# A change to a kernel

A Trainium2 kernel in raw Bass. Each change is traced through the code before it is run; then its result is given, and at the end why.

## The inputs

From the reference program:

~~~python
kernel_name = 'mk_dlrm_tower_d1_rec_r8_d0b268'
~~~

The reference program's inputs, by name, type and shape:

~~~text
dense_ctx: float32 [512, 16]
ids: int32 [512, 39]
tbl_0: float32 [125000, 16]
tbl_1: float32 [1250, 16]
tbl_2: float32 [1000, 16]
tbl_3: float32 [125000, 16]
tbl_4: float32 [1000, 16]
tbl_5: float32 [1250, 16]
tbl_6: float32 [1250, 16]
tbl_7: float32 [125000, 16]
tbl_8: float32 [1000, 16]
tbl_9: float32 [125000, 16]
tbl_10: float32 [1000, 16]
tbl_11: float32 [12500, 16]
tbl_12: float32 [1000, 16]
tbl_13: float32 [1000, 16]
tbl_14: float32 [12500, 16]
tbl_15: float32 [12500, 16]
tbl_16: float32 [125000, 16]
tbl_17: float32 [12500, 16]
tbl_18: float32 [12500, 16]
tbl_19: float32 [1000, 16]
tbl_20: float32 [125000, 16]
tbl_21: float32 [1000, 16]
tbl_22: float32 [125000, 16]
tbl_23: float32 [125000, 16]
tbl_24: float32 [1000, 16]
tbl_25: float32 [1000, 16]
tbl_26: float32 [1000, 16]
tbl_27: float32 [12500, 16]
tbl_28: float32 [125000, 16]
tbl_29: float32 [12500, 16]
tbl_30: float32 [1000, 16]
tbl_31: float32 [1000, 16]
tbl_32: float32 [12500, 16]
tbl_33: float32 [1250, 16]
tbl_34: float32 [125000, 16]
tbl_35: float32 [12500, 16]
tbl_36: float32 [125000, 16]
tbl_37: float32 [1250, 16]
tbl_38: float32 [1250, 16]
W_top1: float32 [272, 512]
b_top1: float32 [512]
W_top2: float32 [512, 256]
b_top2: float32 [256]
W_top3: float32 [256, 1]
L0_rec_W0: float32 [1521, 128]
L0_rec_W1: float32 [4992, 128]
~~~

## The kernel

This version passes the check below.

~~~python
from contextlib import ExitStack
import concourse.bass as bass
from concourse import mybir
F32 = mybir.dt.float32
F32R = mybir.dt.float32r
BF16 = mybir.dt.bfloat16
I32 = mybir.dt.int32
ALU = mybir.AluOpType
ACT = mybir.ActivationFunctionType
BATCH, FIELDS, DIM, MAPS = 512, 39, 16, 128
DENSE, HID1, HID2 = 16, 512, 256
H1, H2 = HID1 // 128, HID2 // 128
TILE = 128
TILES = BATCH // TILE
SHIFTS = FIELDS // 2 + 1
PER_PASS = 3
ROWS = PER_PASS * FIELDS
PASSES = -(-SHIFTS // PER_PASS)
LAST_ROWS = (SHIFTS - PER_PASS * (PASSES - 1)) * FIELDS
UNITS = 4
UNIT_B = TILE // UNITS
UNIT = UNIT_B * DIM
PART_D = DIM // UNITS
CHUNK = 128 // DIM
UNIT_CHUNKS = UNIT_B // CHUNK
AUG = FIELDS + 1
SMALL_BLOCKS = 10
SMALL_COLS = SMALL_BLOCKS * DIM
PER_BANK = 512 // SMALL_COLS
SPLIT = ()
LAG = 4
BUFFERS = LAG + 1
SPLIT_AT = (30, 24, 21)
SUM_GROUP = 3
SUM_FROM = 11
def finish_steps(t):
    return ([("sum", t, m, 0) for m in range(0, FIELDS, SUM_GROUP)]
            + [("hidden", t, k, 0) for k in range(H1 + H2)] + [("y", t, 0, 0)])
def schedule():
    steps = [("split", 0, 0, 0)] + [("parts", 0, g, 0) for g in range(UNITS)]
    later = []
    passes = [(u, k) for u in range(UNITS) for k in range(PASSES)]
    finish = []
    todo = [(t, i) for t in range(TILES) for i in range(len(passes))]
    for at in range(len(todo) + LAG):
        if at < len(todo):
            t, i = todo[at]
            if t and i == 0:
                while at and prepared < t:
                    steps += [("split", t, 0, 0)] + [("parts", t, g, 0) for g in range(UNITS)]
                    prepared = t
            elif t + 1 < TILES and i == SPLIT_AT[t]:
                steps.append(("split", t + 1, 0, 0))
            elif t + 1 < TILES and i == SPLIT_AT[t] + 2:
                steps += [("parts", t + 1, g, 0) for g in range(UNITS)]
                prepared = t + 1
            if at == 0:
                prepared = 0
            steps.append(("rotate", t, *passes[i]))
            if t and i == SUM_FROM:
                finish = finish_steps(t - 1)
            if finish:
                steps.append(finish.pop(0))
        if later:
            steps += later.pop(0)
        if at >= LAG:
            t, i = todo[at - LAG]
            u, k = passes[i]
            steps.append(("contract", t, u, k))
            if k == PASSES - 1:
                own = range(u * UNIT_CHUNKS, (u + 1) * UNIT_CHUNKS)
                later = [[]] + [[("turn", t, c, 0)] * (c in own) + [("gram", t, c - 1, 0)] * (c - 1 in own)
                                for c in [*own, own[-1] + 1]]
    return steps + finish + sum(later, []) + finish_steps(TILES - 1)
STEPS = schedule()
class Fills:
    def __init__(self, banks):
        self.banks, self.number, self.of, self.before, self.last = banks, {}, {}, {}, {}
    def add(self, step, bank):
        self.before[step] = self.last.get(bank)
        self.last[bank] = self.number[step] = len(self.number)
        self.of[step] = self.banks[bank]
    def up_to(self, step):
        return self.number[step] + 1
def build(nc, ids, tables, small, first_ids, lane_block, W0_pairs, W0_mirror, W1, dense_t, W_top1, b_top1, W_top2, b_top2, W_top3,
          rotations, eye, same_row, out):
    n_small = small.shape[1] // SMALL_COLS
    n_picks = -(-n_small // PER_BANK)
    picks = [slice(g * PER_BANK, min((g + 1) * PER_BANK, n_small)) for g in range(n_picks)]
    ctx = ExitStack()
    with ctx:
        def sb(name, shape, dt=F32):
            return ctx.enter_context(nc.sbuf_tensor(name, shape, dt))
        def banks(name, n):
            return [ctx.enter_context(nc.psum_tensor(f"{name}{i}", [128, 512], F32)) for i in range(n)]
        def sem(name):
            return ctx.enter_context(nc.semaphore(name))
        ids_sb = sb("ids_sb", [TILE, TILES, FIELDS], I32)
        rot_f32 = sb("rot_f32", [ROWS, (1 + PASSES) * ROWS])
        rot = sb("rot", [ROWS, 1 + PASSES, ROWS], BF16)
        eye_sb = sb("eye_sb", [128, 128])
        eye_bf = sb("eye_bf", [128, 128], BF16)
        same_sb = sb("same_sb", [128, CHUNK])
        pair_w = sb("pair_w", [ROWS, PASSES, MAPS])
        mirror_w = sb("mirror_w", [ROWS, PASSES, MAPS])
        pair_hi = sb("pair_hi", [ROWS, PASSES, MAPS], F32R)
        pair_lo = sb("pair_lo", [ROWS, PASSES, MAPS], F32R)
        w1_sb = sb("w1_sb", [MAPS, FIELDS, MAPS])
        wt1 = sb("wt1", [128, 2, HID1])
        wt1_dense = sb("wt1_dense", [DENSE, HID1])
        wt2 = sb("wt2", [128, H1, HID2])
        wt3 = sb("wt3", [128, H2])
        bt1 = sb("bt1", [128, H1])
        bt2 = sb("bt2", [128, H2])
        dense_sb = sb("dense_sb", [DENSE, BATCH])
        emb = [sb(f"emb{i}", [TILE, FIELDS, DIM]) for i in range(2)]
        rest = sb("rest", [TILE, FIELDS, DIM])
        parts = sb("parts", [TILE, DIM, ROWS], BF16)
        parts_t = [sb(f"parts_t{i}", [ROWS, TILE, DIM], BF16) for i in range(2)]
        left = sb("left", [ROWS, TILE * DIM])
        prod = [sb(f"prod{i}", [ROWS, UNIT]) for i in range(BUFFERS)]
        prod_hi = [sb(f"prod_hi{i}", [ROWS, UNIT], F32R) for i in range(BUFFERS)]
        prod_lo = [sb(f"prod_lo{i}", [ROWS, UNIT], F32R) for i in range(BUFFERS)]
        x1 = sb("x1", [MAPS, TILE * DIM])
        turned = [sb(f"turned{i}", [128, MAPS + FIELDS]) for i in range(2)]
        blocks = [sb(f"blocks{i}", [128, CHUNK, AUG]) for i in range(2)]
        gram_flat = [sb(f"gram{i}", [MAPS, AUG * TILE]) for i in range(2)]
        gram = [g[:, :].rearrange("n (m b) -> n m b", b=TILE) for g in gram_flat]
        z2 = sb("z2", [MAPS, TILE])
        h1 = sb("h1", [128, H1, TILE])
        h2 = sb("h2", [128, H2, TILE])
        y_sb = sb("y_sb", [1, BATCH])
        lane_block_sb = sb("lane_block_sb", [128, 1 + SMALL_BLOCKS])
        block_id = sb("block_id", [TILE, n_small], I32)
        block_mask = sb("block_mask", [TILE, n_small, SMALL_BLOCKS])
        ids_cols, table_cols, pick_cols = n_small * TILE, n_small * SMALL_COLS, PER_BANK * SMALL_COLS
        one_hot = gram_flat[0][:, 0:ids_cols].rearrange("v (f b) -> v f b", b=TILE)
        lane_id = gram_flat[0][:, ids_cols:2 * ids_cols].bitcast(I32).rearrange("v (f b) -> v f b", b=TILE)
        small_sb = gram_flat[1][:, 0:table_cols].rearrange("v (f h d) -> v f h d", h=SMALL_BLOCKS, d=DIM)
        picked = [gram_flat[1][:, table_cols + i * pick_cols:table_cols + (i + 1) * pick_cols].rearrange(
            "b (f h d) -> b f h d", h=SMALL_BLOCKS, d=DIM) for i in range(2)]
        factors = Fills(banks("factors", 2))
        turns = Fills(banks("turns", 2))
        sums = Fills(banks("sums", 2))
        grams = Fills(banks("grams", 1))
        tops = Fills(banks("tops", 1))
        remainders, diagonals = {}, {}
        unit_bank = 0
        for s in STEPS:
            kind, t, i, k = s
            if kind == "rotate":
                factors.add(s, len(factors.number) % 2)
                if k in SPLIT:
                    remainders[s] = len(remainders)
            if kind == "turn":
                diagonals[s] = len(diagonals)
            if kind in ("parts", "turn") or (kind == "rotate" and k == 0):
                turns.add(s, len(turns.number) % 2)
            if kind == "contract" and k == 0:
                unit_bank = 1 - unit_bank
            if kind == "contract" and k == PASSES - 1:
                sums.add(s, unit_bank)
            if kind == "hidden":
                over = t == TILES - 1
                sums.add(s, i % 2 if over else 1 - unit_bank)
            if kind == "gram":
                grams.add(s, 0)
            if (kind == "sum" and i == 0) or kind == "y":
                tops.add(s, 0)
        ids_in, consts_in, pairs_in = sem("ids_in"), sem("consts_in"), sem("pairs_in")
        w1_in, top_in, out_written = sem("w1_in"), sem("top_in"), sem("out_written")
        TOP_IN = 7 * 16
        first_ids_in = sem("first_ids_in")
        small_in = [sem(f"small_in{g}") for g in range(n_picks)]
        one_hot_ready = sem("one_hot_ready")
        picks_full = sem("picks_full")
        gathered = [sem(f"gathered{i}") for i in range(2)]
        emb_read = sem("emb_read")
        own_step = sem("own_step")
        parts_ready = sem("parts_ready")
        consts_ready = sem("consts_ready")
        pair_w_ready = sem("pair_w_ready")
        factors_full, factors_out = sem("factors_full"), sem("factors_out")
        turns_full, turns_out = sem("turns_full"), sem("turns_out")
        sums_full, sums_out = sem("sums_full"), sem("sums_out")
        grams_full, grams_out = sem("grams_full"), sem("grams_out")
        tops_full, tops_out = sem("tops_full"), sem("tops_out")
        hi_ready = sem("hi_ready")
        lo_ready = sem("lo_ready")
        blocks_ready = sem("blocks_ready")
        block = ctx.enter_context(nc.Block())
        def unit(step):
            return slice(step[2] * UNIT, (step[2] + 1) * UNIT)
        def pass_rows(k):
            return slice(0, ROWS if k < PASSES - 1 else LAST_ROWS)
        def buffer(buffers, step):
            _, t, u, k = step
            return buffers[((t * UNITS + u) * PASSES + k) % BUFFERS]
        def pick_bank(g):
            return (factors.banks + turns.banks + sums.banks + grams.banks + tops.banks)[g]
        def batch_rows(t):
            return slice(t * TILE, (t + 1) * TILE)
        @block.sync
        def _(sp):
            sp.dma_start(ids_sb[:, :, :], ids.rearrange("(t p) f -> p t f", p=TILE)).then_inc(ids_in, 16)
            sp.dma_start(lane_block_sb[:, :], lane_block).then_inc(first_ids_in, 16)
            sp.dma_start(lane_id[:, :, :].rearrange("v f b -> v (f b)"),
                         first_ids.broadcast_to([128, n_small * TILE])).then_inc(first_ids_in, 16)
            sp.dma_start(rot_f32[:, :], rotations).then_inc(consts_in, 16)
            sp.dma_start(eye_sb[:, :], eye).then_inc(consts_in, 16)
            sp.dma_start(same_sb[:, :], same_row).then_inc(consts_in, 16)
            full = (PASSES - 1) * ROWS
            for dst, src in ((pair_w, W0_pairs), (mirror_w, W0_mirror)):
                sp.dma_start(dst[:, 0:PASSES - 1, :],
                             src[0:full, :].rearrange("(t p) o -> p t o", p=ROWS)).then_inc(pairs_in, 16)
                sp.dma_start(dst[0:LAST_ROWS, PASSES - 1, :], src[full:full + LAST_ROWS, :]).then_inc(pairs_in, 16)
            sp.dma_start(w1_sb[:, :, :], W1.rearrange("(m n) o -> n m o", n=MAPS)).then_inc(w1_in, 16)
            sp.dma_start(wt1[:, :, :], W_top1[0:2 * MAPS, :].rearrange("(k p) h -> p k h", p=128)).then_inc(top_in, 16)
            sp.dma_start(wt1_dense[:, :], W_top1[2 * MAPS:2 * MAPS + DENSE, :]).then_inc(top_in, 16)
            sp.dma_start(wt2[:, :, :], W_top2.rearrange("(k p) h -> p k h", p=128)).then_inc(top_in, 16)
            sp.dma_start(wt3[:, :], W_top3).then_inc(top_in, 16)
            sp.dma_start(bt1[:, :], b_top1).then_inc(top_in, 16)
            sp.dma_start(bt2[:, :], b_top2).then_inc(top_in, 16)
            sp.dma_start(dense_sb[:, :], dense_t).then_inc(top_in, 16)
            sp.wait_ge(tops_out, len(tops.number))
            sp.dma_start(out.rearrange("b one -> one b"), y_sb[:, :]).then_inc(out_written, 16)
            sp.wait_ge(out_written, 16)
        @block.gpsimd
        def _(pool):
            pool.wait_ge(ids_in, 16)
            for t in range(TILES):
                if t >= 2:
                    pool.wait_ge(emb_read, t - 1)
                for f in range(n_small if t == 0 else 0, FIELDS):
                    nc.gpsimd.indirect_dma_start(
                        emb[t % 2][:, f, :], None, tables[f],
                        bass.IndirectOffsetOnAxis(ap=ids_sb[:, t, f:f + 1], axis=0)).then_inc(gathered[t % 2], 16)
        @block.vector
        def _(dve):
            own = 0
            def then_wait(ins):
                nonlocal own
                own += 1
                ins.then_inc(own_step, 1)
                dve.wait_ge(own_step, own)
            dve.wait_ge(first_ids_in, 32)
            for g, fs in enumerate(picks):
                then_wait(nc.vector.tensor_scalar(lane_id[:, fs, :], lane_id[:, fs, :], 127, None, ALU.bitwise_and))
                nc.vector.tensor_scalar(one_hot[:, fs, :], lane_id[:, fs, :], lane_block_sb[:, 0:1], None,
                                        ALU.is_equal).then_inc(one_hot_ready, 1)
            dve.wait_ge(ids_in, 16)
            then_wait(nc.vector.tensor_scalar(block_id[:, :], ids_sb[:, 0, 0:n_small], 7, None, ALU.logical_shift_right))
            then_wait(nc.vector.tensor_tensor(
                block_mask[:, :, :], block_id[:, :].unsqueeze(2).to_broadcast([TILE, n_small, SMALL_BLOCKS]),
                lane_block_sb[:, 1:].unsqueeze(1).to_broadcast([TILE, n_small, SMALL_BLOCKS]), ALU.is_equal))
            for g, fs in enumerate(picks):
                n = fs.stop - fs.start
                dve.wait_ge(picks_full, g + 1)
                then_wait(nc.vector.tensor_tensor(
                    picked[g % 2][:, 0:n, :, :],
                    pick_bank(g)[:, 0:n * SMALL_COLS].rearrange("b (f h d) -> b f h d", f=n, h=SMALL_BLOCKS),
                    block_mask[:, fs, :].unsqueeze(3).to_broadcast([TILE, n, SMALL_BLOCKS, DIM]), ALU.mult))
                then_wait(nc.vector.tensor_reduce(emb[0][:, fs, :], picked[g % 2][:, 0:n, :, :].rearrange("b f h d -> b f d h"),
                                                  mybir.AxisListType.X, ALU.add))
            dve.wait_ge(consts_in, 48)
            nc.vector.tensor_copy(rot[:, :, :], rot_f32[:, :].rearrange("p (k q) -> p k q", q=ROWS)).then_inc(consts_ready, 1)
            nc.vector.tensor_copy(eye_bf[:, :], eye_sb[:, :]).then_inc(consts_ready, 1)
            for buf in blocks:
                nc.vector.tensor_copy(buf[:, :, FIELDS:AUG].rearrange("p c one -> p (c one)"), same_sb[:, :]).then_inc(consts_ready, 1)
            dve.wait_ge(pairs_in, 64)
            for k in range(PASSES):
                rows = pass_rows(k)
                then_wait(nc.vector.tensor_tensor(pair_w[rows, k, :], pair_w[rows, k, :], mirror_w[rows, k, :], ALU.add))
                if k == 0:
                    then_wait(nc.vector.tensor_scalar(pair_w[0:FIELDS, 0, :], pair_w[0:FIELDS, 0, :], 0.5, None, ALU.mult))
                if k in SPLIT:
                    then_wait(nc.vector.tensor_copy(pair_hi[rows, k, :], pair_w[rows, k, :]))
                    then_wait(nc.vector.tensor_tensor(pair_lo[rows, k, :], pair_w[rows, k, :],
                                                      pair_hi[rows, k, :].bitcast(F32), ALU.subtract))
            dve.sem_inc(pair_w_ready, 1)
            def split_embeddings(t):
                source = emb[t % 2][:, :, :]
                high, mid, low = (parts[:, :, i * FIELDS:(i + 1) * FIELDS].rearrange("b d m -> b m d")
                                  for i in range(3))
                by_dma = (t // 2 + 1) * FIELDS - (n_small if t % 2 == 0 else 0)
                dve.wait_ge(gathered[t % 2], 16 * by_dma)
                then_wait(nc.vector.tensor_copy(high, source))
                then_wait(nc.vector.tensor_tensor(rest[:, :, :], source, high, ALU.subtract))
                dve.sem_inc(emb_read, 1)
                then_wait(nc.vector.tensor_copy(mid, rest[:, :, :]))
                nc.vector.tensor_tensor(low, rest[:, :, :], mid, ALU.subtract).then_inc(parts_ready, 1)
            def multiply_pairs(s):
                _, t, u, k = s
                rows = pass_rows(k)
                if k == 0:
                    dve.wait_ge(turns_out, turns.up_to(s))
                dve.wait_ge(factors_full, factors.up_to(s))
                nc.vector.tensor_tensor(buffer(prod, s)[rows, :], left[rows, unit(s)],
                                        factors.of[s][rows, :], ALU.mult).then_inc(factors_out, 1)
            def take_remainder(s):
                rows = pass_rows(s[3])
                dve.wait_ge(hi_ready, remainders[s] + 1)
                nc.vector.tensor_tensor(buffer(prod_lo, s)[rows, :], buffer(prod, s)[rows, :],
                                        buffer(prod_hi, s)[rows, :].bitcast(F32), ALU.subtract).then_inc(lo_ready, 1)
            def spread_fields(s):
                c = s[2]
                dve.wait_ge(turns_out, turns.up_to(s))
                fields = turned[c % 2][:, MAPS:MAPS + FIELDS]
                nc.vector.tensor_tensor(blocks[c % 2][:, :, 0:FIELDS],
                                        fields.unsqueeze(1).to_broadcast([128, CHUNK, FIELDS]),
                                        same_sb[:, :].unsqueeze(2).to_broadcast([128, CHUNK, FIELDS]),
                                        ALU.mult).then_inc(blocks_ready, 1)
            rotations_done = [s for s in STEPS if s[0] == "rotate"]
            product = None
            for s in STEPS:
                kind, t, i, k = s
                if kind == "split":
                    split_embeddings(t)
                if kind == "rotate":
                    multiply_pairs(s)
                    if product:
                        take_remainder(product)
                    product = s if k in SPLIT else None
                    if product and s == rotations_done[-1]:
                        take_remainder(product)
                if kind == "turn":
                    spread_fields(s)
        @block.scalar
        def _(act):
            for g, fs in enumerate(picks):
                act.dma_start(small_sb[:, fs, :, :].rearrange("v f h d -> v (f h d)"),
                              small[:, fs.start * SMALL_COLS:fs.stop * SMALL_COLS]).then_inc(small_in[g], 16)
            for s in STEPS:
                kind, t, i, k = s
                if kind == "parts":
                    act.wait_ge(turns_full, turns.up_to(s))
                    nc.scalar.copy(parts_t[t % 2][:, :, i * PART_D:(i + 1) * PART_D].rearrange("q b d -> q d b"),
                                   turns.of[s][0:ROWS, 0:PART_D * TILE // 2].bitcast(BF16).rearrange(
                                       "q (d b) -> q d b", b=TILE)).then_inc(turns_out, 1)
                if kind == "rotate" and k == 0:
                    act.wait_ge(turns_full, turns.up_to(s))
                    nc.scalar.copy(left[:, unit(s)], turns.of[s][0:ROWS, :]).then_inc(turns_out, 1)
                if kind == "rotate" and k in SPLIT:
                    act.wait_ge(factors_out, factors.up_to(s))
                    nc.scalar.copy(buffer(prod_hi, s)[pass_rows(k), :], buffer(prod, s)[pass_rows(k), :]).then_inc(hi_ready, 1)
                if kind == "contract" and k == PASSES - 1:
                    act.wait_ge(sums_full, sums.up_to(s))
                    nc.scalar.copy(x1[:, unit(s)], sums.of[s][:, :]).then_inc(sums_out, 1)
                if kind == "turn":
                    act.wait_ge(turns_full, turns.up_to(s))
                    nc.scalar.copy(turned[i % 2][:, :], turns.of[s][:, 0:MAPS + FIELDS]).then_inc(turns_out, 1)
                if kind == "gram":
                    act.wait_ge(grams_full, grams.up_to(s))
                    nc.scalar.copy(gram[t % 2][:, :, i * CHUNK:(i + 1) * CHUNK],
                                   grams.of[s][:, 0:CHUNK * AUG].rearrange("n (b m) -> n m b", m=AUG)).then_inc(grams_out, 1)
                if kind == "sum" and i + SUM_GROUP >= FIELDS:
                    first = (kind, t, 0, 0)
                    act.wait_ge(tops_full, tops.up_to(first))
                    nc.scalar.copy(z2[:, :], tops.of[first][:, 0:TILE]).then_inc(tops_out, 1)
                if kind == "hidden":
                    h, bias, n = (h1, bt1, i) if i < H1 else (h2, bt2, i - H1)
                    act.wait_ge(top_in, TOP_IN)
                    act.wait_ge(sums_full, sums.up_to(s))
                    nc.scalar.activation(h[:, n, :], sums.of[s][:, 0:TILE], ACT.Relu, bias=bias[:, n:n + 1]).then_inc(sums_out, 1)
                if kind == "y":
                    act.wait_ge(tops_full, tops.up_to(s))
                    nc.scalar.copy(y_sb[:, batch_rows(t)], tops.of[s][0:1, 0:TILE]).then_inc(tops_out, 1)
        @block.tensor
        def _(pe):
            mm = nc.tensor.matmul
            def wait_free(fills, out_sem, s):
                if fills.before[s] is not None:
                    pe.wait_ge(out_sem, fills.before[s] + 1)
            def transpose_parts(s):
                _, t, g, _ = s
                pe.wait_ge(parts_ready, t + 1)
                wait_free(turns, turns_out, s)
                dst = turns.of[s][0:ROWS, 0:PART_D * TILE // 2].bitcast(BF16)
                for i in range(PART_D):
                    last = nc.tensor.transpose(dst[:, i * TILE:(i + 1) * TILE], parts[:, g * PART_D + i, :], eye_bf[:, :])
                last.then_inc(turns_full, 1)
            def rotate(s):
                _, t, u, k = s
                moving = parts_t[t % 2][:, u * UNIT_B:(u + 1) * UNIT_B, :].rearrange("q b d -> q (b d)")
                if k == 0:
                    pe.wait_ge(turns_out, turns.up_to(("parts", t, UNITS - 1, 0)))
                    wait_free(turns, turns_out, s)
                    mm(turns.of[s][0:ROWS, :], rot[:, 0, :], moving, start=True, stop=True).then_inc(turns_full, 1)
                wait_free(factors, factors_out, s)
                mm(factors.of[s][0:ROWS, :], rot[:, 1 + k, :], moving, start=True, stop=True).then_inc(factors_full, 1)
            def contract(s):
                _, t, u, k = s
                rows, source, fill = pass_rows(k), ("rotate", t, u, k), ("contract", t, u, PASSES - 1)
                if k == 0:
                    wait_free(sums, sums_out, fill)
                if k in SPLIT:
                    pe.wait_ge(lo_ready, remainders[source] + 1)
                    hi, lo = buffer(prod_hi, source)[rows, :], buffer(prod_lo, source)[rows, :]
                    terms = [(pair_hi[rows, k, :], hi), (pair_lo[rows, k, :], hi), (pair_hi[rows, k, :], lo)]
                else:
                    pe.wait_ge(factors_out, factors.up_to(source))
                    terms = [(pair_w[rows, k, :], buffer(prod, source)[rows, :])]
                for n, (weights, moving) in enumerate(terms):
                    last = mm(sums.of[fill][:, :], weights, moving, start=(k == 0 and n == 0),
                              stop=(k == PASSES - 1 and n == len(terms) - 1))
                if k == PASSES - 1:
                    last.then_inc(sums_full, 1)
            def turn_over(s):
                _, t, c, _ = s
                cols = slice(c * CHUNK * DIM, (c + 1) * CHUNK * DIM)
                wait_free(turns, turns_out, s)
                chunk = parts_t[t % 2][:, c * CHUNK:(c + 1) * CHUNK, :].rearrange("q b d -> q (b d)")
                mm(turns.of[s][:, MAPS:MAPS + FIELDS], chunk, rot[:, 0, 0:FIELDS], start=True, stop=True)
                if c % UNIT_CHUNKS == 0:
                    pe.wait_ge(sums_out, sums.up_to(("contract", t, c // UNIT_CHUNKS, PASSES - 1)))
                nc.tensor.transpose(turns.of[s][:, 0:MAPS], x1[:, cols], eye_sb[:, :]).then_inc(turns_full, 1)
            def gram_block(s):
                _, t, c, _ = s
                wait_free(grams, grams_out, s)
                pe.wait_ge(blocks_ready, diagonals["turn", t, c, 0] + 1)
                mm(grams.of[s][:, 0:CHUNK * AUG], turned[c % 2][:, 0:MAPS],
                   blocks[c % 2][:, :, :].rearrange("p b m -> p (b m)"), start=True, stop=True).then_inc(grams_full, 1)
            def layer2(s):
                _, t, m0, _ = s
                acc = tops.of["sum", t, 0, 0][:, 0:TILE]
                if m0 == 0:
                    wait_free(tops, tops_out, s)
                    pe.wait_ge(w1_in, 16)
                    pe.wait_ge(grams_out, grams.up_to(("gram", t, UNITS * UNIT_CHUNKS - 1, 0)))
                for m in range(m0, min(m0 + SUM_GROUP, FIELDS)):
                    last = mm(acc, w1_sb[:, m, :], gram[t % 2][:, m, :], start=(m == 0), stop=(m == FIELDS - 1))
                if m == FIELDS - 1:
                    last.then_inc(tops_full, 1)
            def hidden(s):
                _, t, i, _ = s
                wait_free(sums, sums_out, s)
                acc = sums.of[s][:, 0:TILE]
                if i < H1:
                    cols = slice(i * 128, (i + 1) * 128)
                    pe.wait_ge(top_in, TOP_IN)
                    mm(acc, wt1[:, 0, cols], gram[t % 2][:, FIELDS, :], start=True, stop=False)
                    mm(acc, wt1_dense[:, cols], dense_sb[:, batch_rows(t)], start=False, stop=False)
                    pe.wait_ge(tops_out, tops.up_to(("sum", t, 0, 0)))
                    mm(acc, wt1[:, 1, cols], z2[:, :], start=False, stop=True).then_inc(sums_full, 1)
                else:
                    pe.wait_ge(sums_out, sums.up_to(("hidden", t, H1 - 1, 0)))
                    for j in range(H1):
                        last = mm(acc, wt2[:, j, (i - H1) * 128:(i - H1 + 1) * 128], h1[:, j, :], start=(j == 0), stop=(j == H1 - 1))
                    last.then_inc(sums_full, 1)
            def output(s):
                t = s[1]
                wait_free(tops, tops_out, s)
                pe.wait_ge(sums_out, sums.up_to(("hidden", t, H1 + H2 - 1, 0)))
                for j in range(H2):
                    last = mm(tops.of[s][0:1, 0:TILE], wt3[:, j:j + 1], h2[:, j, :], start=(j == 0), stop=(j == H2 - 1))
                last.then_inc(tops_full, 1)
            for g, fs in enumerate(picks):
                pe.wait_ge(small_in[g], 16)
                pe.wait_ge(one_hot_ready, g + 1)
                for n, f in enumerate(range(fs.start, fs.stop)):
                    last = mm(pick_bank(g)[:, n * SMALL_COLS:(n + 1) * SMALL_COLS], one_hot[:, f, :],
                              small_sb[:, f, :, :].rearrange("v h d -> v (h d)"), start=True, stop=True)
                last.then_inc(picks_full, 1)
            pe.wait_ge(consts_ready, 4)
            pe.wait_ge(pair_w_ready, 1)
            do = {"parts": transpose_parts, "rotate": rotate, "contract": contract, "turn": turn_over,
                  "gram": gram_block, "sum": layer2, "hidden": hidden, "y": output}
            for s in STEPS:
                if s[0] in do:
                    do[s[0]](s)
def kernel(**inputs):
    import numpy as np
    import concourse.bacc as bacc
    from concourse.bass_utils import run_bass_kernel_spmd
    field = np.arange(ROWS) % FIELDS
    distance = np.arange(ROWS) // FIELDS
    shifts = [0 * distance] + [PER_PASS * k + distance for k in range(PASSES)]
    rotations = np.concatenate([(field[:, None] == (field + s)[None, :] % FIELDS) for s in shifts], axis=1)
    eye = np.eye(128, dtype=np.float32)
    same_row = (np.arange(128)[:, None] // DIM == np.arange(CHUNK)[None, :])
    sizes = [inputs[f"tbl_{f}"].shape[0] for f in range(FIELDS)]
    order = [f for f in range(FIELDS) if sizes[f] <= 128 * SMALL_BLOCKS]
    n_small = len(order)
    order += [f for f in range(FIELDS) if sizes[f] > 128 * SMALL_BLOCKS]
    small = np.zeros((n_small, SMALL_BLOCKS * 128, DIM), np.float32)
    for i, f in enumerate(order[:n_small]):
        small[i, :sizes[f]] = np.asarray(inputs[f"tbl_{f}"])
    small = small.reshape(n_small, SMALL_BLOCKS, 128, DIM).transpose(2, 0, 1, 3).reshape(128, -1)
    ids = np.ascontiguousarray(np.asarray(inputs["ids"])[:, order])
    lane_block = np.concatenate([np.arange(128)[:, None], np.tile(np.arange(SMALL_BLOCKS), (128, 1))], axis=1)
    W0 = np.asarray(inputs["L0_rec_W0"]).reshape(FIELDS, FIELDS, MAPS)[order][:, order]
    m = np.tile(np.arange(FIELDS), SHIFTS)
    n = (m + np.repeat(np.arange(SHIFTS), FIELDS)) % FIELDS
    arrays = {
        "ids": ids,
        "small": np.ascontiguousarray(small),
        "first_ids": np.ascontiguousarray(ids[:TILE, :n_small].T).reshape(1, -1),
        "lane_block": lane_block.astype(np.float32),
        **{f"tbl_{f}": np.asarray(inputs[f"tbl_{f}"]) for f in range(FIELDS)},
        "W0_pairs": np.ascontiguousarray(W0[m, n]),
        "W0_mirror": np.ascontiguousarray(W0[n, m]),
        "W1": np.asarray(inputs["L0_rec_W1"]).reshape(FIELDS, MAPS, MAPS)[order].reshape(-1, MAPS),
        "dense_t": np.ascontiguousarray(np.asarray(inputs["dense_ctx"]).T),
        "W_top1": np.asarray(inputs["W_top1"]),
        "W_top2": np.asarray(inputs["W_top2"]),
        **{name: np.ascontiguousarray(np.asarray(inputs[name]).reshape(-1, 128).T)
           for name in ("b_top1", "b_top2", "W_top3")},
        "rotations": rotations.astype(np.float32),
        "eye": eye,
        "same_row": same_row.astype(np.float32),
    }
    nc = bacc.Bacc("TRN2", target_bir_lowering=False, num_devices=1)
    ap = {name: nc.dram_tensor(name, a.shape, mybir.dt.from_np(a.dtype), kind="ExternalInput").ap()
          for name, a in arrays.items()}
    out = nc.dram_tensor("out", (BATCH, 1), F32, kind="ExternalOutput").ap()
    build(nc, ap["ids"], [ap[f"tbl_{f}"] for f in order], ap["small"], ap["first_ids"], ap["lane_block"], ap["W0_pairs"], ap["W0_mirror"], ap["W1"],
          ap["dense_t"], ap["W_top1"], ap["b_top1"], ap["W_top2"], ap["b_top2"], ap["W_top3"],
          ap["rotations"], ap["eye"], ap["same_row"], out)
    result = run_bass_kernel_spmd(nc, [arrays], core_ids=[0])
    return result.results[0]["out"]
~~~

## The check

Each version is built for the chip and then run in the instruction-level simulator with its race detector on. The run must end, and the outputs must be finite and agree with the reference within bounds. A version can fail by a data race, a semaphore race, a deadlock, NaN or inf, wrong values, a read of memory that it has not written, or a refusal by the build. The simulator fills memory that was never written with NaN and refuses most reads of bytes that still belong to an earlier tile.

## Change 1, to the kernel above

~~~diff
--- before.py
+++ after.py
@@ -28,7 +28,7 @@
 SMALL_COLS = SMALL_BLOCKS * DIM
 PER_BANK = 512 // SMALL_COLS
 SPLIT = ()
-LAG = 4
+LAG = 6
 BUFFERS = LAG + 1
 SPLIT_AT = (30, 24, 21)
 SUM_GROUP = 3
~~~

### Trace

1. The diff has one hunk. `LAG = 4` becomes `LAG = 6`, so `BUFFERS = LAG + 1` goes from 5 to 7. Touched: the counts of `prod`, `prod_hi` and `prod_lo`, the modulus in `buffer`, and in `schedule()` the point where each "contract" and the "turn"/"gram" steps behind it are emitted. Every `Fills` number and bank parity follows from the new `STEPS`. `SUM_FROM = 11` and `SPLIT_AT` are unchanged.

2. Space. UNIT = 32*16 = 512 fp32 = 2048 bytes, and three arrays gain two buffers each, 12,288 bytes. Large items per partition: prod family 43,008, both grams 40,960, w1_sb 19,968, the four pair arrays 14,336, parts_t 8192, left 8192, x1 8192. The remainder (wt1, wt2, emb, parts, rot, and so on) is near 42,000. The total is about 185,000 bytes, roughly 180 KiB. The Trainium skill's SBUF page gives about 208 KiB usable, so it fits. PSUM stays at 2+2+2+1+1 = 8 banks.

3. Is a `prod` buffer rewritten before its contraction has read it? Rotation n writes slot n % 7, last used by rotation n-7. Contraction n-7 is emitted at at = n-1, after rotation n-1 and before rotation n. `multiply_pairs` waits on `factors_full` of rotation n, which PE issues after contraction n-7. The Trainium skill's tensor-engine page says matmuls complete in program order, so that increment also covers the earlier read. Closed by `dve.wait_ge(factors_full, factors.up_to(s))`.

4. Now `later`. For unit j counted over all tiles, the last pass is at = 7j+6, and its contraction comes at 7j+12. There `later = [[]] + ...` receives 1 + 5 = 6 entries, popped from 7j+13 to 7j+18. The next assignment is at 7j+19, when the list is empty, so no turn or gram is lost.

5. First trip, j = 0: contract k=6 at at = 12, empty entry at 13, turn 0 at 14, turn 1 and gram 0 at 15, turn 2 and gram 1 at 16, turn 3 and gram 2 at 17, gram 3 at 18. `turned` and `blocks` alternate on c % 2; turn c+2 follows gram c on PE. Its `turns_full` lets ACT overwrite `turned`, and `turns_out` then lets DVE overwrite `blocks`. Sound.

6. Last unit of tile 0, j = 3: contract k=6 at at = 33, which is t=1, i=5. Then i=6 pops the empty entry, i=7 turn 12, i=8 turn 13 and gram 12, i=9 turn 14 and gram 13, i=10 turn 15 and gram 14, i=11 gram 15.

7. Does tile 0's first "sum" step come after gram 15? At t=1, i=11 the order inside one iteration is: `steps.append(("rotate", t, *passes[i]))`, then `if t and i == SUM_FROM: finish = finish_steps(t - 1)`, then `steps.append(finish.pop(0))`, and only afterwards `if later: steps += later.pop(0)`. So ("sum", 0, 0, 0) precedes ("gram", 0, 15, 0) in `STEPS`. With LAG 4, gram 15 fell at i=9, two iterations ahead of the sum; the new lag moves it to i=11, behind the sum.

8. What PE does there. `layer2` with m0 == 0 executes `pe.wait_ge(grams_out, grams.up_to(("gram", t, UNITS * UNIT_CHUNKS - 1, 0)))`. Tile 0's grams are numbered 0 to 15, so it waits for 16. `Fills` is filled from all of `STEPS` beforehand, so the lookup succeeds while the kernel is built.

9. Can anything else raise `grams_out` to 16? Only ACT's gram copy increments it, after `act.wait_ge(grams_full, grams.up_to(s))`. The sixteenth `grams_full` comes from `gram_block` for chunk 15, which sits after the blocked wait in PE's own instruction stream. `grams_out` stops at 15. PE never passes the wait, and ACT and DVE then starve.

10. Does a different fault come earlier? `parts_t[1]` is first written at t=1, i=0, while the turns of tile 0 read `parts_t[0]`. `split` and `parts` for tile 2 come at i = 24 and 26 of tile 1, beyond the stuck point. `left` and `x1` keep their turns and sums waits. No earlier fault appears.

11. Weighing: the cycle in steps 7 to 9 is fixed in program order and met on every schedule, in the second tile. The forecast is a deadlock at the first `layer2` wait.

Verdict before the run: it deadlocks (chance of passing: 2 in 100).

### Result

The version deadlocked.

~~~text
DeadlockException: Deadlock detected!
simulate(): machine quiescent with 31 timeline(s) still parked — deadlock:
  core 0 I-1088: parked on SemWait { wait: SyncWait { sync_type: semaphore, id: 129, ant_name: Some("grams_full"), wait_mode: sem_ge_imm, wait_value: Some(16), wait_reg: None }, receive_overhead_ns: 8 }
  core 0 I-1775: parked on SemWait { wait: SyncWait { sync_type: semaphore, id: 130, ant_name: Some("grams_out"), wait_mode: sem_ge_imm, wait_value: Some(16), wait_reg: None }, receive_overhead_ns: 29 }
[cut]
~~~

## Trying a fix

Step 7 found it, and steps 8 and 9 fit the message. The wait in `layer2` is the one parked on `grams_out` for 16, and ACT's copy of gram 15 is the one parked on `grams_full` for 16. `SUM_FROM` has to exceed 11, the iteration of gram 15.

~~~diff
--- before.py
+++ after.py
@@ -33,5 +33,5 @@
 SPLIT_AT = (30, 24, 21)
 SUM_GROUP = 3
-SUM_FROM = 11
+SUM_FROM = 12
 def finish_steps(t):
     return ([("sum", t, m, 0) for m in range(0, FIELDS, SUM_GROUP)]
~~~

Gram 15 stays at i=11 and the first "sum" moves to i=12, so the sixteenth `grams_out` needs only earlier steps. The 20 finish steps now take i=12 to 27 and four later slots. The last three "hidden" steps and "y" of tile 2 follow the final contraction, and `1 - unit_bank` still names the bank that no open contraction holds. `gram` is next rewritten at i=15 or later, after "y" at i=3. The lag and the buffers stay; an unseen race is the remaining risk. Chance of passing: 94 in 100.

The patched version passed the check.

The run confirms that moving the first "sum" behind gram 15 ends the deadlock, with data and semaphore checks passed in the simulator; the patched version was not run on a chip. It cures the fault and keeps `LAG = 6`. It gives up one iteration of overlap: tile 2's fourth "hidden" step now follows the last contraction. `SUM_FROM` could be written as `LAG + 6`, since the literal does not follow a further change of the lag.

## Why change 1 failed

The tensor engine takes its steps in the order of `STEPS`, so a wait that needs a matmul issued later in the same stream cannot be met. This rule comes from the code. Before the change the lag protected the order, with gram 15 at i = 9 and the sum at i = 11. A chip would hang too (not run): no other line increments `grams_out`, and the Trainium skill's debugging page lists unsatisfiable semaphore waits as a cause of hangs.

The trace in hindsight. The forecast of a deadlock was right, and by the real cause: step 7 decided it, and steps 8 and 9 followed it to the end. Recounted, the positions in steps 6 and 7 and the 43,008 bytes of the prod family hold. The space estimate of step 2, partly rounded, met no refusal. Step 3's buffer reuse is closed by the code; the stopped run could not test the later reuse, but the patched version went through it with seven buffers and passed.

To carry over. When a pipeline lag in a static schedule changes, recompute where the last delayed producer lands against any consumer pinned to a fixed index, including the append order inside that same iteration. An in-order engine that waits for work issued later in its own stream never proceeds.
